# A change to a kernel

A Trainium2 kernel in raw Bass. Each change is traced through the code before it is run; then its result is given, and at the end why.

## The inputs

From the reference program:

~~~python
kernel_name = 'mk_dlrm_tower_d1_rec_r8_172a84'
~~~

The reference program's inputs, by name, type and shape:

~~~text
dense_ctx: float32 [512, 16]
ids: int32 [512, 39]
tbl_0: float32 [12500, 16]
tbl_1: float32 [1000, 16]
tbl_2: float32 [1250, 16]
tbl_3: float32 [1000, 16]
tbl_4: float32 [125000, 16]
tbl_5: float32 [12500, 16]
tbl_6: float32 [1250, 16]
tbl_7: float32 [1000, 16]
tbl_8: float32 [1000, 16]
tbl_9: float32 [12500, 16]
tbl_10: float32 [12500, 16]
tbl_11: float32 [125000, 16]
tbl_12: float32 [12500, 16]
tbl_13: float32 [1000, 16]
tbl_14: float32 [12500, 16]
tbl_15: float32 [1250, 16]
tbl_16: float32 [125000, 16]
tbl_17: float32 [1000, 16]
tbl_18: float32 [1000, 16]
tbl_19: float32 [1250, 16]
tbl_20: float32 [125000, 16]
tbl_21: float32 [12500, 16]
tbl_22: float32 [125000, 16]
tbl_23: float32 [1250, 16]
tbl_24: float32 [12500, 16]
tbl_25: float32 [12500, 16]
tbl_26: float32 [125000, 16]
tbl_27: float32 [125000, 16]
tbl_28: float32 [125000, 16]
tbl_29: float32 [1250, 16]
tbl_30: float32 [12500, 16]
tbl_31: float32 [1250, 16]
tbl_32: float32 [1000, 16]
tbl_33: float32 [1250, 16]
tbl_34: float32 [1250, 16]
tbl_35: float32 [12500, 16]
tbl_36: float32 [12500, 16]
tbl_37: float32 [12500, 16]
tbl_38: float32 [1250, 16]
W_top1: float32 [272, 512]
b_top1: float32 [512]
W_top2: float32 [512, 256]
b_top2: float32 [256]
W_top3: float32 [256, 1]
L0_rec_W1: float32 [128, 39, 39]
L0_rec_b1: float32 [128]
L0_rec_W2: float32 [128, 128, 39]
L0_rec_b2: float32 [128]
~~~

## The kernel

This version passes the check below.

~~~python
from contextlib import ExitStack
import concourse.bass as bass
from concourse import mybir
ALU = mybir.AluOpType
ACT = mybir.ActivationFunctionType
AX_X = mybir.AxisListType.X
F32 = mybir.dt.float32
F32R = mybir.dt.float32r
I32 = mybir.dt.int32
P = 128
B, M, D = 512, 39, 16
S = 128
TILES = B // P
QN = 4
DH = 2
DQ = D // QN
QH = QN // DH
N = DQ * P
CHUNKS = TILES * QN
SHIFTS = (M + 1) // 2
KG = P // M
L1_ROWS = KG * M
L1_TILES = -(-SHIFTS // KG)
L1_LAST = (SHIFTS - KG * (L1_TILES - 1)) * M
X_ROWS = M + KG * L1_TILES - 1
MG = 4
HG = P // MG
J = M // MG
I = S // HG
SINGLE = M - MG * J
L2_TILES = I * J + SINGLE
XB = J + SINGLE
G3 = 3
JG = J // G3
GROUPS = L2_TILES // G3
G6 = 2
UNITS = -(-GROUPS // G6)
SPLIT_UNITS = [1, 3, 5]
WHOLE_UNITS = [u for u in range(UNITS) if u not in SPLIT_UNITS]
SPLIT = [k for k in range(GROUPS) if k // G6 in SPLIT_UNITS]
WHOLE = [k for k in range(GROUPS) if k // G6 not in SPLIT_UNITS]
RING = 2
L1_FIRST = 3
H1, H2 = 512, 256
O1, O2 = H1 // P, H2 // P
DENSE = 16
SMALL = 6 + 2 * O2 + O1
def in_register(engine, value):
    return value if isinstance(value, int) else engine.snap(value)
def build(nc, dense_ctx, ids, tables, W_top1, b_top1, W_top2, b_top2, W_top3, W1, b1, W2, b2, out):
    assert SHIFTS // L1_TILES == L1_LAST // M and J % G3 == 0 and SINGLE == G3 and L2_TILES % G3 == 0
    assert I % G6 == 0 and GROUPS == G6 * (UNITS - 1) + 1
    assert UNITS == 7 and SPLIT_UNITS == [1, 3, 5]
    assert QN * len(WHOLE_UNITS) % RING == 0 and QN * len(SPLIT_UNITS) % RING == 0
    with ExitStack() as ctx:
        def sb(name, shape, dt=F32):
            return ctx.enter_context(nc.sbuf_tensor(name, shape, dt))
        def ps(name, shape):
            return ctx.enter_context(nc.psum_tensor(name, shape, F32))
        def sem(name):
            return ctx.enter_context(nc.semaphore(name))
        x_scratch = nc.dram_tensor("x_scratch", [CHUNKS, X_ROWS, N], F32)
        x1_scratch = nc.dram_tensor("x1_scratch", [2, S, N], F32)
        ident = sb("ident", [P, P])
        ids_sb = sb("ids_sb", [P, TILES, M], I32)
        dense_sb = sb("dense_sb", [P, TILES, DENSE])
        denseT = sb("denseT", [DENSE, TILES * P])
        emb = sb("emb", [P, M, D])
        xT = sb("xT", [DH * M, QN // DH, N])
        w1T = sb("w1T", [P, L1_TILES, S])
        w2T = sb("w2T", [P, len(WHOLE), G3, S])
        w2H = sb("w2H", [P, len(SPLIT), G3, S], F32R)
        w2L = sb("w2L", [P, len(SPLIT), G3, S], F32R)
        b1_sb = sb("b1_sb", [S, 1])
        b2_sb = sb("b2_sb", [S, 1])
        wt1a = sb("wt1a", [P, 2, H1])
        wt1b = sb("wt1b", [DENSE, H1])
        wt2 = sb("wt2", [P, O1, H2])
        wt3 = sb("wt3", [P, O2, 1])
        bt1 = sb("bt1", [P, O1])
        bt2 = sb("bt2", [P, O2])
        l1_a = sb("l1_a", [P, N])
        l1_b = sb("l1_b", [P, L1_TILES, N])
        x0_rep = sb("x0_rep", [P, XB, N])
        x1_rep = sb("x1_rep", [P, 2, I, N])
        whole = sb("whole", [P, RING, G6, G3, N])
        to_split = sb("to_split", [P, G6, G3, N])
        high = sb("high", [P, G6, G3, N], F32R)
        low = sb("low", [P, RING, G6, G3, N], F32R)
        x1 = sb("x1", [S, QN, DQ, P])
        x2 = sb("x2", [S, QN, DQ, P])
        p1 = sb("p1", [S, P])
        p2 = sb("p2", [S, 2, P])
        h1 = sb("h1", [P, O1, P])
        h2 = sb("h2", [P, O2, P])
        y_sb = sb("y_sb", [1, P])
        w2_raw = x0_rep[:].rearrange("p a n -> p (a n)")[:, 0:S * M].rearrange("p (h m) -> p h m", m=M)
        w2_packed = whole[:].rearrange("p a e c n -> p (a e c n)")[:, 0:I * J * P]
        w1_sym = x0_rep[:].rearrange("p a n -> p (a n)")[:, S * M:S * M + SHIFTS * M]
        w1_raw = x1_rep[:, 1, :, :].rearrange("p a n -> p (a n)")[:, 0:M * M]
        x1_ps = [ps(f"x1_ps{i}", [P, N]) for i in range(2)]
        x2_ps = [ps(f"x2_ps{i}", [P, N]) for i in range(2)]
        tr_ps = [ps(f"tr_ps{i}", [P, N]) for i in range(2)]
        h_ps = ps("h_ps", [P, N])
        y_ps = ps("y_ps", [P, N])
        last_h = [bank[:, 0:P] for bank in (h_ps, tr_ps[0], tr_ps[1], x1_ps[0])]
        ids_in = sem("ids_in")
        w1_in = sem("w1_in")
        w2_in = sem("w2_in")
        small_in = sem("small_in")
        ident_zero = sem("ident_zero")
        ident_ready = sem("ident_ready")
        gathered = sem("gathered")
        w1_symmetric = sem("w1_symmetric")
        w2_packed_act = sem("w2_packed_act")
        w2_packed_dve = sem("w2_packed_dve")
        w_turned = sem("w_turned")
        w_copied = sem("w_copied")
        w_low = sem("w_low")
        x_turned = sem("x_turned")
        x_copied = sem("x_copied")
        x_scratched = sem("x_scratched")
        l1_in_first = sem("l1_in_first")
        l1_in_rest = sem("l1_in_rest")
        x0_rep_in = [sem(f"x0_rep_in{j}") for j in range(JG + 1)]
        x1_rep_in = [sem(f"x1_rep_in{i}") for i in range(2)]
        prod1_ready = sem("prod1_ready")
        l1_done = sem("l1_done")
        x1_ready = sem("x1_ready")
        x1_scratched = sem("x1_scratched")
        prod2_made = sem("prod2_made")
        high_ready = sem("high_ready")
        low_ready = sem("low_ready")
        whole_used = sem("whole_used")
        high_used = sem("high_used")
        low_used = sem("low_used")
        x2_ready = sem("x2_ready")
        p1_ready = sem("p1_ready")
        p2_ready = sem("p2_ready")
        h1_summed = sem("h1_summed")
        h1_ready = sem("h1_ready")
        h2_summed = sem("h2_summed")
        h2_ready = sem("h2_ready")
        y_summed = sem("y_summed")
        y_ready = sem("y_ready")
        y_out = sem("y_out")
        w1_tiles = [w1_sym[:, j * L1_ROWS:min((j + 1) * L1_ROWS, SHIFTS * M)] for j in range(L1_TILES)]
        w2_tiles = [w2_packed[:, n * P:(n + 1) * P] for n in range(I * J)]
        w2_tiles += [w2_raw[:, :, J * MG + n] for n in range(SINGLE)]
        banks = [w1_tiles[0:3], w1_tiles[3:6], w1_tiles[6:7]]
        banks += [w2_tiles[n:n + G3] for n in range(0, L2_TILES, G3)]
        heights = [L1_ROWS, L1_ROWS, L1_LAST] + [P] * GROUPS
        def pack_w2(engine_copy, k):
            g, i = divmod(k, I)
            dst = w2_packed[:, k * G3 * P:(k + 1) * G3 * P].rearrange("s (c a h) -> s c a h", c=G3, a=MG)
            src = w2_raw[:, i:S:I, 0:J * MG].rearrange("s h (a g c) -> s g c a h", a=MG, c=G3)[:, g]
            return engine_copy(dst, src)
        def bank_dst(n):
            if n < 3:
                return w1T[0:heights[n], 3 * n:3 * n + len(banks[n]), :]
            return w2H[:, SPLIT.index(n - 3)] if n - 3 in SPLIT else w2T[:, WHOLE.index(n - 3)]
        def bank_src(n):
            return tr_ps[n % 2][0:heights[n], 0:len(banks[n]) * S].rearrange("p (k s) -> p k s", s=S)
        BANKS = len(banks) + 1
        block = ctx.enter_context(nc.Block())
        @block.sync
        def _(sp):
            sp.dma_start(ids_sb[:], ids.rearrange("(t p) f -> p t f", p=P)).then_inc(ids_in, 16)
            sp.dma_start(w1_raw, W1.rearrange("s h m -> s (h m)")).then_inc(w1_in, 16)
            sp.dma_start(w2_raw, W2).then_inc(w2_in, 16)
            sp.dma_start(dense_sb[:], dense_ctx.rearrange("(t p) c -> p t c", p=P)).then_inc(small_in, 16)
            sp.dma_start(b1_sb[:], b1.rearrange("(s a) -> s a", a=1)).then_inc(small_in, 16)
            sp.dma_start(b2_sb[:], b2.rearrange("(s a) -> s a", a=1)).then_inc(small_in, 16)
            sp.dma_start(wt1a[:], W_top1[0:2 * P, :].rearrange("(k p) n -> p k n", p=P)).then_inc(small_in, 16)
            sp.dma_start(wt1b[:], W_top1[2 * P:2 * P + DENSE, :]).then_inc(small_in, 16)
            sp.dma_start(wt2[:], W_top2.rearrange("(k p) n -> p k n", p=P)).then_inc(small_in, 16)
            for vector, columns in ((W_top3.rearrange("k a -> (k a)"), wt3[:, :, 0]), (b_top1, bt1), (b_top2, bt2)):
                for k in range(vector.shape[0] // P):
                    sp.dma_start(columns[:, k:k + 1], vector[k * P:(k + 1) * P].rearrange("(p a) -> p a", a=1)
                                 ).then_inc(small_in, 16)
            def store_x_half(t, k, at):
                for base, rows in zip(at, (M, X_ROWS - M)):
                    dst = bass.AP(x_scratch, base + k * X_ROWS * N, [[N, rows], [QH * X_ROWS * N, DH], [1, N]])
                    sp.dma_start(dst, xT[0:DH * rows, k, :]).then_inc(x_scratched, 16)
            def store_x(t):
                at = [in_register(sp, (QN * t * X_ROWS + r0) * N) for r0 in (0, M)]
                sp.wait_ge(x_copied, QH * (t + 1))
                for k in range(QH):
                    store_x_half(t, k, at)
            def load_l1(t, q):
                g = QN * t + q
                base = in_register(sp, g * X_ROWS * N)
                if q == 0 and not (isinstance(t, int) and t == 0):
                    sp.wait_ge(x_scratched, 16 * 2 * QH * (t + 1))
                sp.dma_start(l1_a[0:L1_ROWS, :],
                             bass.AP(x_scratch, base, [[0, KG], [N, M], [1, N]])).then_inc(l1_in_first, 16)
                for a, b, arrived in ((0, L1_FIRST, l1_in_first), (L1_FIRST, L1_TILES, l1_in_rest)):
                    sp.dma_start(l1_b[0:L1_ROWS, a:b, :],
                                 bass.AP(x_scratch, base + a * N, [[L1_TILES * N, KG], [N, M], [1, (b - a) * N]])
                                 ).then_inc(arrived, 16)
            def load_x0_rep(t, q, j):
                g = QN * t + q
                base = in_register(sp, g * X_ROWS * N)
                if not (isinstance(g, int) and g == 0):
                    used = UNITS * (g - 1) + (I // G6 * (j + 1) if j < JG else UNITS)
                    sp.wait_ge(prod2_made, used)
                if j < JG:
                    at, src = G3 * j * N, [[J * N, MG], [0, HG], [1, G3 * N]]
                else:
                    at, src = MG * J * N, [[0, P], [1, SINGLE * N]]
                sp.dma_start(x0_rep[:, G3 * j:G3 * (j + 1), :],
                             bass.AP(x_scratch, base + at, src)).then_inc(x0_rep_in[j], 16)
            def repeat_x1(t, q):
                g, par = QN * t + q, q % 2
                sp.wait_ge(x1_ready, g + 1)
                sp.dma_start(x1_scratch[par], x1[:, q, :, :].rearrange("s d b -> s (d b)")).then_inc(x1_scratched, 16)
                sp.wait_ge(x1_scratched, 16 * (g + 1))
                sp.dma_start(x1_rep[:, par, :, :],
                             bass.AP(x1_scratch, par * S * N, [[0, MG], [I * N, HG], [1, I * N]])
                             ).then_inc(x1_rep_in[par], 16)
            def step(t, q, ahead=True, ahead2=True, store_next=False):
                t1, q1 = (t, q + 1) if q + 1 < QN else (t + 1, 0)
                t2, q2 = (t, q + 2) if q + 2 < QN else (t + 1, q + 2 - QN)
                if ahead:
                    load_x0_rep(t1, q1, 0)
                    repeat_x1(t1, q1)
                    if ahead2:
                        load_l1(t2, q2)
                    for j in range(1, JG + 1):
                        load_x0_rep(t1, q1, j)
                if store_next:
                    store_x(t + 1)
            def store_y(t):
                at = in_register(sp, P * t)
                sp.wait_ge(y_ready, t + 1)
                sp.dma_start(bass.AP(out.tensor, at, [[P, 1], [1, P]]), y_sb[:]).then_inc(y_out, 16)
            sp.wait_ge(x_copied, 1)
            store_x_half(0, 0, (0, M * N))
            sp.wait_ge(x_scratched, 16 * 2)
            load_l1(0, 0)
            sp.wait_ge(x_copied, QH)
            store_x_half(0, 1, (0, M * N))
            sp.wait_ge(w_turned, BANKS)
            load_x0_rep(0, 0, 0)
            repeat_x1(0, 0)
            for j in range(1, JG + 1):
                load_x0_rep(0, 0, j)
            sp.wait_ge(x_scratched, 16 * 2 * QH)
            load_l1(0, 1)
            step(0, 0)
            with sp.Fori(0, TILES - 1) as t:
                step(t, 1, store_next=True)
                step(t, 2)
                step(t, 3)
                step(t + 1, 0)
                store_y(t)
            step(TILES - 1, 1)
            step(TILES - 1, 2, ahead2=False)
            store_y(TILES - 1)
            sp.wait_ge(y_out, 16 * TILES)
        @block.gpsimd
        def _(pool):
            nc.gpsimd.memset(ident[:], 0.0).then_inc(ident_zero, 1)
            pool.wait_ge(ident_zero, 1)
            nc.gpsimd.affine_select(out=ident[:], in_=ident[:], compare_op=ALU.not_equal, fill=1.0, base=0,
                                    pattern=[[-1, P]], channel_multiplier=1).then_inc(ident_ready, 1)
            pool.wait_ge(ids_in, 16)
            for t in range(TILES):
                if t >= 1:
                    pool.wait_ge(x_turned, QH * t)
                for f in range(M):
                    nc.gpsimd.indirect_dma_start(
                        out=emb[:, f, :], out_offset=None, in_=tables[f],
                        in_offset=bass.IndirectOffsetOnAxis(ap=ids_sb[:, t, f:f + 1], axis=0)
                    ).then_inc(gathered, 16)
        @block.vector
        def _(dve):
            dve.wait_ge(w1_in, 16)
            def w1_run(first, count):
                return w1_raw[:, first:first + (count - 1) * (M + 1) + 1:M + 1]
            nc.vector.tensor_copy(w1_sym[:, 0:M], w1_run(0, M)).then_inc(w1_symmetric, 1)
            for k in range(1, SHIFTS):
                at = (k % L1_TILES * KG + k // L1_TILES) * M
                nc.vector.tensor_tensor(w1_sym[:, at:at + M - k], w1_run(k, M - k), w1_run(k * M, M - k),
                                        ALU.add).then_inc(w1_symmetric, 1)
                nc.vector.tensor_tensor(w1_sym[:, at + M - k:at + M], w1_run((M - k) * M, k),
                                        w1_run(M - k, k), ALU.add).then_inc(w1_symmetric, 1)
            dve.wait_ge(w2_in, 16)
            for k in range(I * JG // 2, I * JG):
                pack_w2(nc.vector.tensor_copy, k).then_inc(w2_packed_dve, 1)
            for b, k in enumerate(SPLIT):
                dve.wait_ge(w_copied, k + 3 + 1)
                nc.vector.tensor_tensor(w2L[:, b], bank_src(k + 3), w2H[:, b].bitcast(F32),
                                        ALU.subtract).then_inc(w_low, 1)
            def products1(t, q):
                g = QN * t + q
                for a, b, arrived, dmas in ((0, L1_FIRST, l1_in_first, 2), (L1_FIRST, L1_TILES, l1_in_rest, 1)):
                    dve.wait_ge(arrived, 16 * dmas * (g + 1))
                    nc.vector.tensor_tensor(
                        l1_b[0:L1_ROWS, a:b, :], l1_a[0:L1_ROWS, None, :].to_broadcast([L1_ROWS, b - a, N]),
                        l1_b[0:L1_ROWS, a:b, :], ALU.mult).then_inc(prod1_ready, 1)
            def product2(t, q, u):
                g, par = QN * t + q, q % 2
                j, pair = divmod(u, I // G6)
                if u == 0:
                    dve.wait_ge(x1_rep_in[par], 16 * (2 * t + q // 2 + 1))
                if pair == 0:
                    dve.wait_ge(x0_rep_in[j], 16 * (g + 1))
                if u in WHOLE_UNITS:
                    n = len(WHOLE_UNITS) * g + WHOLE_UNITS.index(u)
                    dst = whole[:, (len(WHOLE_UNITS) * q + WHOLE_UNITS.index(u)) % RING]
                    if not (isinstance(n, int) and n < RING):
                        dve.wait_ge(whole_used, n - RING + 1)
                else:
                    n = len(SPLIT_UNITS) * g + SPLIT_UNITS.index(u)
                    dst = to_split[:]
                    if not (isinstance(n, int) and n == 0):
                        dve.wait_ge(low_ready, n)
                x0_rows = x0_rep[:, None, G3 * j:G3 * (j + 1), :]
                if j < JG:
                    a = x1_rep[:, par, G6 * pair:G6 * (pair + 1), None, :].to_broadcast([P, G6, G3, N])
                    x0_rows = x0_rows.to_broadcast([P, G6, G3, N])
                else:
                    dst = dst[:, 0:1]
                    a = x1[:, q, :, :].rearrange("s d b -> s (d b)")[:, None, None, :].to_broadcast([P, 1, G3, N])
                nc.vector.tensor_tensor(dst, a, x0_rows, ALU.mult).then_inc(prod2_made, 1)
            def low_part(t, q, u):
                b = SPLIT_UNITS.index(u)
                n = len(SPLIT_UNITS) * (QN * t + q) + b
                slot = (len(SPLIT_UNITS) * q + b) % RING
                if not (isinstance(n, int) and n < RING):
                    dve.wait_ge(low_used, n - RING + 1)
                dve.wait_ge(high_ready, n + 1)
                nc.vector.tensor_tensor(low[:, slot], to_split[:], high[:].bitcast(F32),
                                        ALU.subtract).then_inc(low_ready, 1)
            def sum_d(dst, x, done):
                nc.vector.tensor_reduce(dst, x.rearrange("s q d b -> s b (q d)"), AX_X, ALU.add).then_inc(done, 1)
            def step(t, q, ahead=True, sum_x2_of=None):
                product2(t, q, 0)
                product2(t, q, 1)
                if ahead:
                    t1, q1 = (t, q + 1) if q + 1 < QN else (t + 1, 0)
                    products1(t1, q1)
                low_part(t, q, 1)
                product2(t, q, 2)
                if sum_x2_of is not None:
                    dve.wait_ge(x2_ready, QN * (sum_x2_of + 1))
                    sum_d(p2[:, 0, :], x2[:], p2_ready)
                product2(t, q, 3)
                product2(t, q, 4)
                low_part(t, q, 3)
                if q == QN - 1 and not ahead:
                    dve.wait_ge(x2_ready, CHUNKS - 1)
                    sum_d(p2[:, 0, :], x2[:, 0:QN - 1], p2_ready)
                product2(t, q, 5)
                if q == 2:
                    dve.wait_ge(x1_ready, QN * (t + 1))
                    sum_d(p1[:], x1[:], p1_ready)
                product2(t, q, 6)
                low_part(t, q, 5)
            products1(0, 0)
            dve.wait_ge(w_turned, BANKS)
            step(0, 0)
            with dve.Fori(0, TILES - 1) as t:
                step(t, 1)
                step(t, 2)
                step(t, 3)
                step(t + 1, 0, sum_x2_of=t)
            step(TILES - 1, 1)
            step(TILES - 1, 2)
            step(TILES - 1, 3, ahead=False)
            dve.wait_ge(x2_ready, CHUNKS)
            sum_d(p2[:, 1, :], x2[:, 3:4], p2_ready)
        @block.scalar
        def _(act):
            act.wait_ge(w2_in, 16)
            for k in range(I * JG // 2):
                pack_w2(nc.scalar.copy, k).then_inc(w2_packed_act, 1)
            for n in range(len(banks)):
                act.wait_ge(w_turned, n + 1)
                nc.scalar.copy(bank_dst(n), bank_src(n)).then_inc(w_copied, 1)
            act.wait_ge(w_turned, BANKS)
            nc.scalar.copy(denseT[:], tr_ps[(BANKS - 1) % 2][0:DENSE, 0:TILES * P]).then_inc(w_copied, 1)
            act.wait_ge(small_in, 16 * SMALL)
            def copy_x(t):
                for k in range(QH):
                    act.wait_ge(x_turned, QH * t + k + 1)
                    if k == 0 and not (isinstance(t, int) and t == 0):
                        act.wait_ge(x_scratched, 16 * 2 * QH * t)
                    nc.scalar.copy(xT[:, k, :], tr_ps[k % 2][0:DH * M, :]).then_inc(x_copied, 1)
            def finish_x1(t, q):
                act.wait_ge(l1_done, QN * t + q + 1)
                nc.scalar.activation(x1[:, q, :, :].rearrange("s d b -> s (d b)"), x1_ps[q % 2][:], ACT.Relu,
                                     bias=b1_sb[:, 0:1]).then_inc(x1_ready, 1)
            def finish_x2(t, q):
                act.wait_ge(low_used, len(SPLIT_UNITS) * (QN * t + q + 1))
                nc.scalar.activation(x2[:, q, :, :].rearrange("s d b -> s (d b)"), x2_ps[q % 2][:], ACT.Relu,
                                     bias=b2_sb[:, 0:1]).then_inc(x2_ready, 1)
            def high_part(t, q, u):
                b = SPLIT_UNITS.index(u)
                n = len(SPLIT_UNITS) * (QN * t + q) + b
                if not (isinstance(n, int) and n == 0):
                    act.wait_ge(high_used, n)
                act.wait_ge(prod2_made, UNITS * (QN * t + q) + u + 1)
                nc.scalar.copy(high[:], to_split[:]).then_inc(high_ready, 1)
            def mlp_h1(t):
                act.wait_ge(h1_summed, t + 1)
                for o in range(O1):
                    nc.scalar.activation(h1[:, o, :], h_ps[:, o * P:(o + 1) * P], ACT.Relu,
                                         bias=bt1[:, o:o + 1]).then_inc(h1_ready, 1)
            def mlp_h2(t):
                act.wait_ge(h2_summed, t + 1)
                for o in range(O2):
                    nc.scalar.activation(h2[:, o, :], h_ps[:, o * P:(o + 1) * P], ACT.Relu,
                                         bias=bt2[:, o:o + 1]).then_inc(h2_ready, 1)
            def mlp_y(t):
                act.wait_ge(y_summed, t + 1)
                if not (isinstance(t, int) and t == 0):
                    act.wait_ge(y_out, 16 * t)
                nc.scalar.copy(y_sb[:], y_ps[0:1, 0:P]).then_inc(y_ready, 1)
            def step(t, q, ahead=True, copy_next=False, mlp_of=None):
                for u in SPLIT_UNITS:
                    high_part(t, q, u)
                    if u == 1:
                        if q > 0:
                            finish_x2(t, q - 1)
                        elif not isinstance(t, int):
                            finish_x2(t - 1, QN - 1)
                        if ahead:
                            t1, q1 = (t, q + 1) if q + 1 < QN else (t + 1, 0)
                            finish_x1(t1, q1)
                    if u == 3 and mlp_of is not None:
                        mlp_h1(mlp_of)
                    if u == 5 and mlp_of is not None:
                        mlp_h2(mlp_of)
                        mlp_y(mlp_of)
                if copy_next:
                    copy_x(t + 1)
            copy_x(0)
            finish_x1(0, 0)
            step(0, 0)
            with act.Fori(0, TILES - 1) as t:
                step(t, 1, copy_next=True)
                step(t, 2)
                step(t, 3)
                step(t + 1, 0, mlp_of=t)
            step(TILES - 1, 1)
            step(TILES - 1, 2)
            step(TILES - 1, 3, ahead=False)
            finish_x2(TILES - 1, QN - 1)
            for o in range(O1):
                act.wait_ge(h1_summed, TILES - 1 + o + 1)
                nc.scalar.activation(h1[:, o, :], last_h[o], ACT.Relu, bias=bt1[:, o:o + 1]).then_inc(h1_ready, 1)
            act.wait_ge(h2_summed, TILES)
            for o in range(O2):
                nc.scalar.activation(h2[:, o, :], x2_ps[o][:, 0:P], ACT.Relu, bias=bt2[:, o:o + 1]
                                     ).then_inc(h2_ready, 1)
            mlp_y(TILES - 1)
        @block.tensor
        def _(pe):
            pe.wait_ge(ident_ready, 1)
            def copied(n):
                pe.wait_ge(w_copied, n + 1)
                if n - 3 in SPLIT:
                    pe.wait_ge(w_low, SPLIT.index(n - 3) + 1)
            for n, bank in enumerate(banks):
                if n == 0:
                    pe.wait_ge(w1_symmetric, 2 * SHIFTS - 1)
                if n == 3:
                    pe.wait_ge(w2_packed_act, I * JG // 2)
                    pe.wait_ge(w2_packed_dve, I * JG - I * JG // 2)
                if n >= 2:
                    copied(n - 2)
                for k, src in enumerate(bank):
                    last = nc.tensor.transpose(tr_ps[n % 2][0:heights[n], k * S:(k + 1) * S], src, ident[:])
                last.then_inc(w_turned, 1)
            pe.wait_ge(small_in, 16 * SMALL)
            copied(BANKS - 3)
            for t in range(TILES):
                last = nc.tensor.transpose(tr_ps[(BANKS - 1) % 2][0:DENSE, t * P:(t + 1) * P], dense_sb[:, t, :],
                                           ident[:])
            last.then_inc(w_turned, 1)
            copied(BANKS - 2)
            copied(BANKS - 1)
            def turn_x(t):
                pe.wait_ge(gathered, 16 * M * (t + 1))
                for k in range(QH):
                    for d in range(DQ):
                        src = emb[:].rearrange("b f (e d) -> b (f e) d", e=DH)[:, :, k * DQ + d]
                        last = nc.tensor.transpose(tr_ps[k][0:DH * M, d * P:(d + 1) * P], src, ident[:])
                    last.then_inc(x_turned, 1)
            def layer1(t, q):
                g = QN * t + q
                if not (isinstance(g, int) and g < 2):
                    pe.wait_ge(x1_ready, g - 1)
                for j in range(L1_TILES):
                    rows = L1_ROWS if j < L1_TILES - 1 else L1_LAST
                    if j in (0, L1_FIRST):
                        pe.wait_ge(prod1_ready, 2 * g + (1 if j == 0 else 2))
                    last = nc.tensor.matmul(x1_ps[q % 2][:], w1T[0:rows, j, :], l1_b[0:rows, j, :],
                                            start=(j == 0), stop=(j == L1_TILES - 1))
                last.then_inc(l1_done, 1)
            def tiles_of(u):
                return [(k, k - G6 * u, c) for k in range(G6 * u, min(G6 * (u + 1), GROUPS)) for c in range(G3)]
            def whole_unit(t, q, u):
                g = QN * t + q
                a = WHOLE_UNITS.index(u)
                slot = (len(WHOLE_UNITS) * q + a) % RING
                if u == 0 and not (isinstance(g, int) and g < 2):
                    pe.wait_ge(x2_ready, g - 1)
                pe.wait_ge(prod2_made, UNITS * g + u + 1)
                for k, e, c in tiles_of(u):
                    last = nc.tensor.matmul(x2_ps[q % 2][:], w2T[:, WHOLE.index(k), c, :], whole[:, slot, e, c, :],
                                            start=(k == 0 and c == 0), stop=False)
                last.then_inc(whole_used, 1)
            def high_unit(t, q, u):
                b = SPLIT_UNITS.index(u)
                pe.wait_ge(high_ready, len(SPLIT_UNITS) * (QN * t + q) + b + 1)
                for k, e, c in tiles_of(u):
                    for w in (w2L, w2H):
                        last = nc.tensor.matmul(x2_ps[q % 2][:], w[:, SPLIT.index(k), c, :], high[:, e, c, :],
                                                start=False, stop=False)
                last.then_inc(high_used, 1)
            def low_unit(t, q, u):
                b = SPLIT_UNITS.index(u)
                slot = (len(SPLIT_UNITS) * q + b) % RING
                pe.wait_ge(low_ready, len(SPLIT_UNITS) * (QN * t + q) + b + 1)
                for k, e, c in tiles_of(u):
                    last = nc.tensor.matmul(x2_ps[q % 2][:], w2H[:, SPLIT.index(k), c, :], low[:, slot, e, c, :],
                                            start=False, stop=(k == SPLIT[-1] and c == G3 - 1))
                last.then_inc(low_used, 1)
            def mlp_h1(t):
                pe.wait_ge(p1_ready, t + 1)
                pe.wait_ge(p2_ready, t + 1)
                for o in range(O1):
                    cols = slice(o * P, (o + 1) * P)
                    nc.tensor.matmul(h_ps[:, cols], wt1a[:, 0, cols], p1[:], start=True, stop=False)
                    nc.tensor.matmul(h_ps[:, cols], wt1a[:, 1, cols], p2[:, 0, :], start=False, stop=False)
                    last = nc.tensor.matmul(h_ps[:, cols], wt1b[:, cols], denseT[:, bass.ts(t, P)],
                                            start=False, stop=True)
                last.then_inc(h1_summed, 1)
            def last_mlp_h1():
                t = TILES - 1
                pe.wait_ge(p1_ready, t + 1)
                pe.wait_ge(p2_ready, t + 1)
                for o in range(O1):
                    cols = slice(o * P, (o + 1) * P)
                    nc.tensor.matmul(last_h[o], wt1a[:, 0, cols], p1[:], start=True, stop=False)
                    nc.tensor.matmul(last_h[o], wt1a[:, 1, cols], p2[:, 0, :], start=False, stop=False)
                    nc.tensor.matmul(last_h[o], wt1b[:, cols], denseT[:, t * P:(t + 1) * P], start=False, stop=False)
                pe.wait_ge(p2_ready, t + 2)
                for o in range(O1):
                    nc.tensor.matmul(last_h[o], wt1a[:, 1, o * P:(o + 1) * P], p2[:, 1, :],
                                     start=False, stop=True).then_inc(h1_summed, 1)
            def mlp_h2(t):
                pe.wait_ge(h1_ready, O1 * (t + 1))
                for o in range(O2):
                    cols = slice(o * P, (o + 1) * P)
                    for k in range(O1):
                        last = nc.tensor.matmul(h_ps[:, cols], wt2[:, k, cols], h1[:, k, :],
                                                start=(k == 0), stop=(k == O1 - 1))
                last.then_inc(h2_summed, 1)
            def last_mlp_h2():
                for k in range(O1):
                    pe.wait_ge(h1_ready, O1 * (TILES - 1) + k + 1)
                    for o in range(O2):
                        last = nc.tensor.matmul(x2_ps[o][:, 0:P], wt2[:, k, o * P:(o + 1) * P], h1[:, k, :],
                                                start=(k == 0), stop=(k == O1 - 1))
                last.then_inc(h2_summed, 1)
            def mlp_y(t):
                pe.wait_ge(h2_ready, O2 * (t + 1))
                for k in range(O2):
                    last = nc.tensor.matmul(y_ps[0:1, 0:P], wt3[:, k, :], h2[:, k, :],
                                            start=(k == 0), stop=(k == O2 - 1))
                last.then_inc(y_summed, 1)
            def step(t, q, ahead=True, turn_next=False, mlp_of=None):
                whole_unit(t, q, 0)
                high_unit(t, q, 1)
                if ahead:
                    t1, q1 = (t, q + 1) if q + 1 < QN else (t + 1, 0)
                    layer1(t1, q1)
                low_unit(t, q, 1)
                whole_unit(t, q, 2)
                if mlp_of is not None:
                    mlp_h1(mlp_of)
                high_unit(t, q, 3)
                whole_unit(t, q, 4)
                low_unit(t, q, 3)
                if turn_next:
                    turn_x(t + 1)
                if mlp_of is not None:
                    mlp_h2(mlp_of)
                high_unit(t, q, 5)
                whole_unit(t, q, 6)
                low_unit(t, q, 5)
                if mlp_of is not None:
                    mlp_y(mlp_of)
            turn_x(0)
            layer1(0, 0)
            step(0, 0)
            with pe.Fori(0, TILES - 1) as t:
                step(t, 1, turn_next=True)
                step(t, 2)
                step(t, 3)
                step(t + 1, 0, mlp_of=t)
            step(TILES - 1, 1)
            step(TILES - 1, 2)
            step(TILES - 1, 3, ahead=False)
            last_mlp_h1()
            last_mlp_h2()
            mlp_y(TILES - 1)
_INS = (["dense_ctx", "ids"] + [f"tbl_{f}" for f in range(M)]
        + ["W_top1", "b_top1", "W_top2", "b_top2", "W_top3", "L0_rec_W1", "L0_rec_b1", "L0_rec_W2", "L0_rec_b2"])
def kernel(**inputs):
    import numpy as _np
    import concourse.bacc as _bacc
    from concourse.bass_utils import run_bass_kernel_spmd as _run
    nc = _bacc.Bacc("TRN2", target_bir_lowering=False, num_devices=1)
    arrays, args = {}, []
    for name in _INS:
        a = _np.ascontiguousarray(inputs[name])
        arrays[f"in_{name}_dram"] = a
        args.append(nc.dram_tensor(f"in_{name}_dram", a.shape, mybir.dt.from_np(a.dtype), kind="ExternalInput").ap())
    out = nc.dram_tensor("out_0_dram", (B, 1), F32, kind="ExternalOutput").ap()
    build(nc, args[0], args[1], args[2:2 + M], *args[2 + M:], out)
    r = _run(nc, [arrays], core_ids=[0])
    return r.results[0]["out_0_dram"]
~~~

## The check

Each version is built for the chip and then run in the instruction-level simulator with its race detector on. The run must end, and the outputs must be finite and agree with the reference within bounds. A version can fail by a data race, a semaphore race, a deadlock, NaN or inf, wrong values, a read of memory that it has not written, or a refusal by the build. The simulator fills memory that was never written with NaN and refuses most reads of bytes that still belong to an earlier tile. The race detector takes semaphore waits and drains, with what follows from them, as order. Queue order serves between TensorE's matmuls and transposes, except in the row-tile case below; on another engine it does not order a compute instruction's write after an earlier compute instruction's read, whatever the distance. It also counts as data races, when nothing orders them, two engines on one PSUM bank and 32-partition quadrant, reads included; two matmuls from different row tiles of one tiling mode into one bank and quadrant; and two Pool instructions in which different Q7 cores both read or both write the same 16 partitions, the cores being counted from each operand's start partition. A wait on an engine's compute instruction covers its earlier compute instructions. Most reads of SBUF or PSUM bytes last written under another tensor's name are refused, padding included.

## Change 1, to the kernel above

~~~diff
--- before.py
+++ after.py
@@ -95,6 +95,8 @@
         h2 = sb("h2", [P, O2, P])
         y_sb = sb("y_sb", [1, P])
         w2_raw = x0_rep[:].rearrange("p a n -> p (a n)")[:, 0:S * M].rearrange("p (h m) -> p h m", m=M)
+        whole_tiles = whole[:].rearrange("p a e c n -> p (a e c) n")
+        l1_second = (whole_tiles[:, L1_TILES, :], whole_tiles[:, 0:L1_TILES, :])
         w2_packed = whole[:].rearrange("p a e c n -> p (a e c n)")[:, 0:I * J * P]
         w1_sym = x0_rep[:].rearrange("p a n -> p (a n)")[:, S * M:S * M + SHIFTS * M]
         w1_raw = x1_rep[:, 1, :, :].rearrange("p a n -> p (a n)")[:, 0:M * M]
@@ -123,7 +125,7 @@
         l1_in_first = sem("l1_in_first")
         l1_in_rest = sem("l1_in_rest")
         x0_rep_in = [sem(f"x0_rep_in{j}") for j in range(JG + 1)]
-        x1_rep_in = [sem(f"x1_rep_in{i}") for i in range(2)]
+        x1_rep_in = [[sem(f"x1_rep_in{i}_{pair}") for pair in range(I // G6)] for i in range(2)]
         prod1_ready = sem("prod1_ready")
         l1_done = sem("l1_done")
         x1_ready = sem("x1_ready")
@@ -187,15 +189,16 @@
                 sp.wait_ge(x_copied, QH * (t + 1))
                 for k in range(QH):
                     store_x_half(t, k, at)
-            def load_l1(t, q):
+            def load_l1(t, q, buffers=(l1_a, l1_b)):
                 g = QN * t + q
                 base = in_register(sp, g * X_ROWS * N)
                 if q == 0 and not (isinstance(t, int) and t == 0):
                     sp.wait_ge(x_scratched, 16 * 2 * QH * (t + 1))
-                sp.dma_start(l1_a[0:L1_ROWS, :],
+                factor, seconds = buffers
+                sp.dma_start(factor[0:L1_ROWS, :],
                              bass.AP(x_scratch, base, [[0, KG], [N, M], [1, N]])).then_inc(l1_in_first, 16)
                 for a, b, arrived in ((0, L1_FIRST, l1_in_first), (L1_FIRST, L1_TILES, l1_in_rest)):
-                    sp.dma_start(l1_b[0:L1_ROWS, a:b, :],
+                    sp.dma_start(seconds[0:L1_ROWS, a:b, :],
                                  bass.AP(x_scratch, base + a * N, [[L1_TILES * N, KG], [N, M], [1, (b - a) * N]])
                                  ).then_inc(arrived, 16)
             def load_x0_rep(t, q, j):
@@ -215,9 +218,10 @@
                 sp.wait_ge(x1_ready, g + 1)
                 sp.dma_start(x1_scratch[par], x1[:, q, :, :].rearrange("s d b -> s (d b)")).then_inc(x1_scratched, 16)
                 sp.wait_ge(x1_scratched, 16 * (g + 1))
-                sp.dma_start(x1_rep[:, par, :, :],
-                             bass.AP(x1_scratch, par * S * N, [[0, MG], [I * N, HG], [1, I * N]])
-                             ).then_inc(x1_rep_in[par], 16)
+                for pair in range(I // G6):
+                    src = bass.AP(x1_scratch, (par * S + G6 * pair) * N, [[0, MG], [I * N, HG], [1, G6 * N]])
+                    sp.dma_start(x1_rep[:, par, G6 * pair:G6 * (pair + 1), :], src
+                                 ).then_inc(x1_rep_in[par][pair], 16)
             def step(t, q, ahead=True, ahead2=True, store_next=False):
                 t1, q1 = (t, q + 1) if q + 1 < QN else (t + 1, 0)
                 t2, q2 = (t, q + 2) if q + 2 < QN else (t + 1, q + 2 - QN)
@@ -242,11 +246,11 @@
             store_x_half(0, 1, (0, M * N))
             sp.wait_ge(w_turned, BANKS)
             load_x0_rep(0, 0, 0)
+            sp.wait_ge(x_scratched, 16 * 2 * QH)
+            load_l1(0, 1, l1_second)
             repeat_x1(0, 0)
             for j in range(1, JG + 1):
                 load_x0_rep(0, 0, j)
-            sp.wait_ge(x_scratched, 16 * 2 * QH)
-            load_l1(0, 1)
             step(0, 0)
             with sp.Fori(0, TILES - 1) as t:
                 step(t, 1, store_next=True)
@@ -292,18 +296,19 @@
                 dve.wait_ge(w_copied, k + 3 + 1)
                 nc.vector.tensor_tensor(w2L[:, b], bank_src(k + 3), w2H[:, b].bitcast(F32),
                                         ALU.subtract).then_inc(w_low, 1)
-            def products1(t, q):
+            def products1(t, q, buffers=(l1_a, l1_b)):
                 g = QN * t + q
+                factor, seconds = buffers
                 for a, b, arrived, dmas in ((0, L1_FIRST, l1_in_first, 2), (L1_FIRST, L1_TILES, l1_in_rest, 1)):
                     dve.wait_ge(arrived, 16 * dmas * (g + 1))
                     nc.vector.tensor_tensor(
-                        l1_b[0:L1_ROWS, a:b, :], l1_a[0:L1_ROWS, None, :].to_broadcast([L1_ROWS, b - a, N]),
-                        l1_b[0:L1_ROWS, a:b, :], ALU.mult).then_inc(prod1_ready, 1)
+                        seconds[0:L1_ROWS, a:b, :], factor[0:L1_ROWS, None, :].to_broadcast([L1_ROWS, b - a, N]),
+                        seconds[0:L1_ROWS, a:b, :], ALU.mult).then_inc(prod1_ready, 1)
             def product2(t, q, u):
                 g, par = QN * t + q, q % 2
                 j, pair = divmod(u, I // G6)
-                if u == 0:
-                    dve.wait_ge(x1_rep_in[par], 16 * (2 * t + q // 2 + 1))
+                if u < I // G6:
+                    dve.wait_ge(x1_rep_in[par][u], 16 * (2 * t + q // 2 + 1))
                 if pair == 0:
                     dve.wait_ge(x0_rep_in[j], 16 * (g + 1))
                 if u in WHOLE_UNITS:
@@ -335,10 +340,10 @@
                                         ALU.subtract).then_inc(low_ready, 1)
             def sum_d(dst, x, done):
                 nc.vector.tensor_reduce(dst, x.rearrange("s q d b -> s b (q d)"), AX_X, ALU.add).then_inc(done, 1)
-            def step(t, q, ahead=True, sum_x2_of=None):
+            def step(t, q, layer1_ahead=True, sum_x2_of=None):
                 product2(t, q, 0)
                 product2(t, q, 1)
-                if ahead:
+                if layer1_ahead:
                     t1, q1 = (t, q + 1) if q + 1 < QN else (t + 1, 0)
                     products1(t1, q1)
                 low_part(t, q, 1)
@@ -349,18 +354,19 @@
                 product2(t, q, 3)
                 product2(t, q, 4)
                 low_part(t, q, 3)
-                if q == QN - 1 and not ahead:
-                    dve.wait_ge(x2_ready, CHUNKS - 1)
-                    sum_d(p2[:, 0, :], x2[:, 0:QN - 1], p2_ready)
                 product2(t, q, 5)
+                product2(t, q, 6)
                 if q == 2:
                     dve.wait_ge(x1_ready, QN * (t + 1))
                     sum_d(p1[:], x1[:], p1_ready)
-                product2(t, q, 6)
+                if isinstance(t, int) and (t, q) == (TILES - 1, QN - 1):
+                    dve.wait_ge(x2_ready, CHUNKS - 1)
+                    sum_d(p2[:, 0, :], x2[:, 0:QN - 1], p2_ready)
                 low_part(t, q, 5)
             products1(0, 0)
-            dve.wait_ge(w_turned, BANKS)
-            step(0, 0)
+            products1(0, 1, l1_second)
+            dve.wait_ge(l1_done, 2)
+            step(0, 0, layer1_ahead=False)
             with dve.Fori(0, TILES - 1) as t:
                 step(t, 1)
                 step(t, 2)
@@ -368,7 +374,7 @@
                 step(t + 1, 0, sum_x2_of=t)
             step(TILES - 1, 1)
             step(TILES - 1, 2)
-            step(TILES - 1, 3, ahead=False)
+            step(TILES - 1, 3, layer1_ahead=False)
             dve.wait_ge(x2_ready, CHUNKS)
             sum_d(p2[:, 1, :], x2[:, 3:4], p2_ready)
         @block.scalar
@@ -418,7 +424,7 @@
                 if not (isinstance(t, int) and t == 0):
                     act.wait_ge(y_out, 16 * t)
                 nc.scalar.copy(y_sb[:], y_ps[0:1, 0:P]).then_inc(y_ready, 1)
-            def step(t, q, ahead=True, copy_next=False, mlp_of=None):
+            def step(t, q, layer1_ahead=True, copy_next=False, mlp_of=None):
                 for u in SPLIT_UNITS:
                     high_part(t, q, u)
                     if u == 1:
@@ -426,7 +432,7 @@
                             finish_x2(t, q - 1)
                         elif not isinstance(t, int):
                             finish_x2(t - 1, QN - 1)
-                        if ahead:
+                        if layer1_ahead:
                             t1, q1 = (t, q + 1) if q + 1 < QN else (t + 1, 0)
                             finish_x1(t1, q1)
                     if u == 3 and mlp_of is not None:
@@ -438,7 +444,8 @@
                     copy_x(t + 1)
             copy_x(0)
             finish_x1(0, 0)
-            step(0, 0)
+            finish_x1(0, 1)
+            step(0, 0, layer1_ahead=False)
             with act.Fori(0, TILES - 1) as t:
                 step(t, 1, copy_next=True)
                 step(t, 2)
@@ -446,7 +453,7 @@
                 step(t + 1, 0, mlp_of=t)
             step(TILES - 1, 1)
             step(TILES - 1, 2)
-            step(TILES - 1, 3, ahead=False)
+            step(TILES - 1, 3, layer1_ahead=False)
             finish_x2(TILES - 1, QN - 1)
             for o in range(O1):
                 act.wait_ge(h1_summed, TILES - 1 + o + 1)
@@ -489,7 +496,7 @@
                         src = emb[:].rearrange("b f (e d) -> b (f e) d", e=DH)[:, :, k * DQ + d]
                         last = nc.tensor.transpose(tr_ps[k][0:DH * M, d * P:(d + 1) * P], src, ident[:])
                     last.then_inc(x_turned, 1)
-            def layer1(t, q):
+            def layer1(t, q, products=l1_b):
                 g = QN * t + q
                 if not (isinstance(g, int) and g < 2):
                     pe.wait_ge(x1_ready, g - 1)
@@ -497,7 +504,7 @@
                     rows = L1_ROWS if j < L1_TILES - 1 else L1_LAST
                     if j in (0, L1_FIRST):
                         pe.wait_ge(prod1_ready, 2 * g + (1 if j == 0 else 2))
-                    last = nc.tensor.matmul(x1_ps[q % 2][:], w1T[0:rows, j, :], l1_b[0:rows, j, :],
+                    last = nc.tensor.matmul(x1_ps[q % 2][:], w1T[0:rows, j, :], products[0:rows, j, :],
                                             start=(j == 0), stop=(j == L1_TILES - 1))
                 last.then_inc(l1_done, 1)
             def tiles_of(u):
@@ -573,10 +580,10 @@
                     last = nc.tensor.matmul(y_ps[0:1, 0:P], wt3[:, k, :], h2[:, k, :],
                                             start=(k == 0), stop=(k == O2 - 1))
                 last.then_inc(y_summed, 1)
-            def step(t, q, ahead=True, turn_next=False, mlp_of=None):
+            def step(t, q, layer1_ahead=True, turn_next=False, mlp_of=None):
                 whole_unit(t, q, 0)
                 high_unit(t, q, 1)
-                if ahead:
+                if layer1_ahead:
                     t1, q1 = (t, q + 1) if q + 1 < QN else (t + 1, 0)
                     layer1(t1, q1)
                 low_unit(t, q, 1)
@@ -597,7 +604,8 @@
                     mlp_y(mlp_of)
             turn_x(0)
             layer1(0, 0)
-            step(0, 0)
+            layer1(0, 1, l1_second[1])
+            step(0, 0, layer1_ahead=False)
             with pe.Fori(0, TILES - 1) as t:
                 step(t, 1, turn_next=True)
                 step(t, 2)
@@ -605,7 +613,7 @@
                 step(t + 1, 0, mlp_of=t)
             step(TILES - 1, 1)
             step(TILES - 1, 2)
-            step(TILES - 1, 3, ahead=False)
+            step(TILES - 1, 3, layer1_ahead=False)
             last_mlp_h1()
             last_mlp_h2()
             mlp_y(TILES - 1)
~~~

### Trace

1. Hunks in order.
 - New views: `whole_tiles`, and `l1_second` = (tile 7 of `whole`, tiles 0–6 of `whole`).
 - `x1_rep_in` becomes a 2×2 list of semaphores.
 - SP `load_l1` takes `buffers`; `repeat_x1` sends two DMAs, one per pair.
 - SP prologue: the `x_scratched` 64 wait and `load_l1(0, 1, l1_second)` move before `repeat_x1(0, 0)`.
 - DVE: `products1` takes buffers; `product2` waits per pair; the `p1` and last `p2` sums move past unit 6; `products1(0, 1, l1_second)` joins the prologue, and `w_turned` gives way to `l1_done` 2.
 - ACT: `finish_x1(0, 1)` moves ahead of `step(0, 0)`.
 - PE: `layer1` takes `products`; `layer1(0, 1, l1_second[1])` runs ahead of `step(0, 0)`.
 - The remaining edits rename `ahead` to `layer1_ahead` and pass it as False to `step(0, 0)` on DVE, ACT and PE.

2. Shapes. KG = 3, L1_ROWS = 117, SHIFTS = 20, L1_TILES = 7, L1_LAST = 78 and N = 512. `whole` is [128, 2, 2, 3, 512], so `whole_tiles` is [128, 12, 512]. Tile 7 is [128, 512] and tiles 0:7 are [128, 7, 512], matching `l1_a` and `l1_b`. All operands are fp32 SBUF starting at partition 0, legal for DMA, VectorE and the moving side of a matmul. No new SBUF is allocated.

3. Do the new DMAs overwrite weights still in use? `w2_packed` covers 36·128 = 4608 floats, tiles 0–8 of `whole`, so it overlaps tiles 0–7. Its readers are the PE transposes. SP has passed `sp.wait_ge(w_turned, BANKS)`, and BANKS = 3 + 13 + 1 = 17, so every transpose is complete. The packers' writes precede through `w2_packed_act` and `w2_packed_dve`. This overlap closes.

4. Are the bytes written before they are read? The DMAs fill rows 0:117 of tiles 0–7, `products1` uses the same rows, and `layer1` reads 117 rows, or 78 for j = 6. All go under the name `whole`. Nothing unwritten is read.

5. `product2(0, 0, 0)` then writes slot 0 of `whole`, tiles 0–5, and unit 2 writes slot 1, tiles 6–11. `layer1(0, 1)` must have finished reading. `dve.wait_ge(l1_done, 2)` is met by the second `layer1`, so those writes are ordered. That wait also follows PE's last weight transpose, replacing the deleted `w_turned` wait.

6. Count the `l1_in` semaphores. One `load_l1` gives `l1_in_first` 16 (factor) + 16 (tiles 0:3) = 32, and `l1_in_rest` 16. DVE waits `16 * dmas * (g + 1)`: for g = 0, 32 and 16; for g = 1, 64 and 32. The question is whether chunk 1's DMAs can be in flight while DVE still waits for chunk 0's.

7. Before the change, SP ran `load_x0_rep(0, 0, 0)`, then `repeat_x1(0, 0)`, whose `sp.wait_ge(x1_ready, 1)` needs ACT's `finish_x1(0, 0)`. That needs `l1_done` 1, which needs `prod1_ready` 2, which follows DVE's waits at 32 and 16. `load_l1(0, 1)` came after that, so its increments could not serve chunk 0's waits. In steady state `load_l1(t2, q2)` likewise follows `repeat_x1(t1, q1)`, one chunk ahead.

8. After the change, SP's sequence is: `load_l1(0, 0)`; wait `x_copied` 2; `store_x_half(0, 1, ...)`; wait `w_turned` 17; `load_x0_rep(0, 0, 0)`, which has no wait at g = 0; wait `x_scratched` 64; `load_l1(0, 1, l1_second)`. Test each wait:
 - `x_copied` 2 comes from ACT's `copy_x(0)`, fed by `x_turned`, independent of the `l1` loads.
 - `w_turned` 17 comes from the weight and dense transposes, also independent.
 - `x_scratched` 64 counts the four store DMAs, not the loads.
 None waits on `l1_in_first` or `l1_in_rest`, or on anything derived from `products1(0, 0)`.

9. No wait of SP between the two loads therefore counts chunk 0's increments on the semaphores that they share. For the race detector, DVE's `l1_in_first` wait at 32 can then be met by, say, 16 from chunk 0's factor DMA and 16 from chunk 1's. Likewise `l1_in_rest` at 16 can be met by chunk 1's DMA alone, or a mixture of both. The Trainium skill's page on DMA bandwidth and descriptors states this hazard: two DMAs in flight sharing one semaphore let the later one's early engine completions fill the earlier count, and completion on one issuing engine is not FIFO. Issue order on SP alone therefore does not order these increments. Chunk 0's wait can be met by different increments.

10. Could elapsed time settle it? The `x_scratched` 64 wait lasts a store's round trip, during which chunk 0's load may well land, so the values may come out right. That is no wait for the counts on `l1_in_first` and `l1_in_rest`. The unproved read would be `products1(0, 0)` reading `l1_a` and `l1_b`; the same missing order would make that a data race if the detector reports from the access side.

11. Remaining places, starting with `repeat_x1`. Source offset `(par*S + 2*pair)*N`, strides `[0,4],[4N,32],[1,2N]`: partition a·32 + h gets rows 4h + 2·pair and the next, as before. Units 0 and 1 each wait on their own pair. For one parity, counts grow 16 per reuse: chunks 0, 2, 4 give 16, 32, 48, equal to `16 * (2*t + q//2 + 1)`. A next reuse passes `load_x0_rep`'s `prod2_made` wait, after earlier consumption, so these semaphores are ordered.

12. Moved sums. `sum_d(p1...)` at q = 2 reads `x1` before DVE's `products1(t+1, 0)` in the next step, whose increments feed `layer1` and `finish_x1(t+1, 0)`, so the overwrite of `x1[:, 0]` follows the read. The last `p2` sum waits `x2_ready` 15, which ACT gives in `step(3, 3)` after `high_part` of unit 1, needing `low_used` 45 from the preceding chunk. There is no cycle.

13. Prologue progress. PE's `layer1(0, 1)` needs `prod1_ready` 3 and 4; DVE supplies them after `l1_in_first` 64 and `l1_in_rest` 32; SP issues those loads without needing `x1_ready`. ACT's `finish_x1(0, 1)` needs `l1_done` 2 and precedes `high_part(0, 0, 1)`, which needs `prod2_made` 2. No circular wait appears. `load_l1(0, 2)` in `step(0, 0)` follows `x1_ready` 2, after both first products.

14. Weighing: buffers, shapes and progress close. The shared `l1_in_first` and `l1_in_rest` counts do not, because the early second load lost the `x1_ready` wait that separated it from chunk 0's waits. This is structural on every schedule, even where values survive. The first report is forecast as a semaphore race at DVE's chunk 0 waits, with a data race on `l1_b` as the lesser alternative.

Verdict before the run: it fails with a semaphore race (chance of passing: 8 in 100).

### Result

The version failed with a semaphore race.

~~~text
SemaphoreRace: SP (I-82) increments semaphore 116:l1_in_first from 32 to 48 and is not ordered after DVE (I-935)'s wait for it >= 32, which can be met by SP (I-73) (incremented it to 16), SP (I-74) (incremented it to 32) and also by SP (I-74) (incremented it to 32) and this update: on hardware the wait may pass after either.
~~~

## Trying a fix

Step 9 found it: I-73 and I-74 are chunk 0's `l1_in_first` DMAs, and the update from 32 to 48 is chunk 1's factor load. `l1_in_rest` has the same slip. SP needs chunk 0's full counts, 32 and 16, before `load_l1(0, 1, l1_second)`; waiting there keeps that load ahead of `repeat_x1(0, 0)`.

~~~diff
--- before.py
+++ after.py
@@ -248,4 +248,6 @@
             load_x0_rep(0, 0, 0)
             sp.wait_ge(x_scratched, 16 * 2 * QH)
+            sp.wait_ge(l1_in_first, 32)
+            sp.wait_ge(l1_in_rest, 16)
             load_l1(0, 1, l1_second)
             repeat_x1(0, 0)
~~~

Chunk 1's increments now come after every increment that chunk 0's waits count, so no mixture can meet 32 or 16. The new waits need only DMAs already issued, which adds no cycle. Later loads follow `x1_ready` 2 and hence DVE's waits at 64 and 32. The remaining risk is another fault hidden in the reuse of `whole` or in the moved sums, both of which recount as ordered, so a pass is likely. Chance of passing: 90 in 100.

The patched version passed the check.

The pass confirms that the two waits on SP close the reported race. It does not test the `l1_in_rest` wait alone, and the patched version was not run on a chip. The patch cures the fault. Chunk 1's load stays ahead of `repeat_x1(0, 0)`. `sp.wait_ge(prod1_ready, 2)` at the same place would also order the increments, behind DVE's own waits.

## Why change 1 failed

The deciding rule is the Trainium skill's, on its DMA page: a later DMA's early engine completions can fill an earlier count. Before the change, `repeat_x1(0, 0)` with its `sp.wait_ge(x1_ready, g + 1)` protected the count.

A chip could be harmed if a DMA of chunk 0's load were still in flight when SP issues chunk 1's: `products1(0, 0)` could then read stale `l1_a` or `l1_b`, by the same page. No chip was run.

The trace in hindsight. The forecast before the first run was right. Steps 7 to 9 hold and decided it: the removed `x1_ready` separation, the remaining waits shown independent, and the two loads sharing one count. The message settles `l1_in_first`; `l1_in_rest` has the same missing order in the code but is not named. Step 10's data race alternative was not reported, and the patched version orders the loads that could cause it. The pass agrees with the closures in steps 3, 5 and 11 to 13, in the simulator only.

To carry over. When a DMA load is moved earlier while still incrementing a shared semaphore, and the consumer waits for the previous load's count by itself and not for the total of both, check that some wait between it and the previous load depends either on the consumer having passed its own wait or on the previous load's full count; otherwise the counts can be met by the wrong load.
